# A change to a kernel

A Trainium2 kernel in raw Bass. Each change is traced through the code before it is run; then its result is given, and at the end why.

## The inputs

From the reference program:

~~~python
kernel_name = 'mk_conv_seq_d1_conv_nchw512_r2_c1aab3'
_drawn_inputs = setup_inputs
def setup_inputs(seed: int=0):
    np.random.seed(seed)
    _w = jnp.asarray
    def _rec_inputs():
        import jax
        import jax.numpy as jnp
        _gk = jax.random.key(seed)
        x = 7.22e-05 + 1 * jax.random.normal(jax.random.fold_in(_gk, 1), (4, 256, 32, 32), jnp.float32)
        return x
    x = _rec_inputs()
    def _L0_conv_setup():
        import jax, jax.numpy as jnp
        import numpy as np
        C = 256
        CQK = C // 8
        key = jax.random.key(seed)
        ks = jax.random.split(key, 7)
        s = 0.02
        x = jax.random.normal(ks[0], (4, C, 32, 32), dtype=jnp.float32)
        Wq = jax.random.normal(ks[1], (CQK, C), dtype=jnp.float32) * s
        bq = jnp.zeros((CQK,), dtype=jnp.float32)
        Wk = jax.random.normal(ks[2], (CQK, C), dtype=jnp.float32) * s
        bk = jnp.zeros((CQK,), dtype=jnp.float32)
        Wv = jax.random.normal(ks[3], (C, C), dtype=jnp.float32) * s
        bv = jnp.zeros((C,), dtype=jnp.float32)
        return {'x': x, 'Wq': Wq, 'bq': bq, 'Wk': Wk, 'bk': bk, 'Wv': Wv, 'bv': bv}
    _L0_conv_all = _L0_conv_setup()
    _L0_conv_in = {k: v for k, v in _L0_conv_all.items() if k in ('Wq', 'bq', 'Wk', 'bk', 'Wv', 'bv')}
    del _L0_conv_all
    return {'x': x, 'L0_conv_Wq': _L0_conv_in['Wq'], 'L0_conv_bq': _L0_conv_in['bq'], 'L0_conv_Wk': _L0_conv_in['Wk'], 'L0_conv_bk': _L0_conv_in['bk'], 'L0_conv_Wv': _L0_conv_in['Wv'], 'L0_conv_bv': _L0_conv_in['bv']}
def setup_inputs(seed=0):
    import zlib
    import numpy as np
    out = dict(_drawn_inputs(seed))
    spreads = {'L0_conv_bq': (0.0, 0.8), 'L0_conv_bk': (0.0, 0.8), 'L0_conv_bv': (0.0, 0.1)}
    factors = {'L0_conv_Wq': 4.268, 'L0_conv_Wk': 4.042, 'L0_conv_Wv': 3.241}
    for name, (base, spread) in spreads.items():
        noise = np.random.default_rng([zlib.crc32(name.encode()), seed]).standard_normal(out[name].shape)
        drawn = base * np.exp(spread * noise) if base else spread * noise
        out[name] = jnp.asarray(drawn.astype(out[name].dtype))
    for name, factor in factors.items():
        out[name] = (out[name] * factor).astype(out[name].dtype)
    return out
~~~

## The kernel

This version passes the check below.

~~~python
from contextlib import ExitStack
import concourse.bass as bass
from concourse import mybir
def nonlocal_attention(nc, x, wqk_t, bias_qk, wv_t, bv, out):
    fp32 = mybir.dt.float32
    fp32r = mybir.dt.float32r
    ALU = mybir.AluOpType
    ACT = mybir.ActivationFunctionType
    AX = mybir.AxisListType
    P = 128
    BATCH, C, N = x.shape
    CQK = C // 8
    CT = C // P
    HALF = N // 2
    JT = N // P
    TH = JT // 2
    VT = HALF // C
    PER = 2 * JT
    RING = 8
    AHEAD = 2
    SHIFT = 3 * CQK
    K_A = SHIFT
    K_B = SHIFT + 2
    DMA = 16
    LOAD_PRODUCTS = 8
    WAIT_PRODUCTS = 8
    HI, LO = 0, 1
    QUARTER = N // 4
    LOW, FIRST_LOW = 0, 1
    LOW_BLOCKS = {LOW: (1, 3), FIRST_LOW: (1, 2, 3)}
    CUT_BY_ACT = (0, 9, 11)
    SPLIT_BY_POOL = (0, 9, 11, 13)
    S, QK, V, ROW = "scores", "project q, k", "project v", "shifts to rows"
    FRONT = {0: (S, 6, 0), 1: (S, 7, 0), 2: (QK, 0, 1), 3: (QK, 1, 1),
             7: (S, 0, 1), 8: (S, 1, 1), 9: (S, 2, 1), 10: (S, 3, 1), 11: (V, 0, 1),
             12: (S, 4, 1), 14: (S, 5, 1), 15: (V, 1, 1)}
    SLOT = {item[:2]: n % 2 for n, item in enumerate(FRONT.values())}
    ROWS = {5: (ROW, 1, 0), 13: (ROW, 0, 1)}
    CUT_X = (5, 6, 7, 8)
    SPLIT_X = 12
    x_v = x.rearrange("b (t p) n -> b p t n", p=P)
    out_v = out.rearrange("b (t p) n -> b p t n", p=P)
    ctx = ExitStack()
    with ctx:
        def sb(name, shape, dt=fp32):
            return ctx.enter_context(nc.sbuf_tensor(name, shape, dt))
        def sem(name):
            return ctx.enter_context(nc.semaphore(name))
        x_sb = sb("x_sb", [P, BATCH, CT, N])
        x_hi = sb("x_hi", [P, 2, CT, N], fp32r)
        x_lo = sb("x_lo", [P, 2, CT, N], fp32r)
        wqk = sb("wqk", [P, CT, P])
        wqk_hi = sb("wqk_hi", [P, CT, P], fp32r)
        wqk_lo = sb("wqk_lo", [P, CT, P], fp32r)
        wqk_pair = sb("wqk_pair", [P, CT, P], fp32r)
        qk_rest = sb("qk_rest", [P, N])
        wv = sb("wv", [P, CT, C])
        wv_hi = sb("wv_hi", [P, CT, C], fp32r)
        wv_lo = sb("wv_lo", [P, CT, C], fp32r)
        bias = sb("bias", [P, 2])
        lo_rows = sb("lo_rows", [P, 2])
        lo_bias = sb("lo_bias", [P, 2])
        idle = sb("idle", [P, HALF], mybir.dt.bfloat16)
        bv_sb = sb("bv_sb", [P, CT])
        eye = sb("eye", [P, P])
        eye_r = sb("eye_r", [P, P], fp32r)
        ones = sb("ones", [P, N])
        qk_cut = sb("qk_cut", [P, N], fp32r)
        qk_parts = sb("qk_parts", [P, N], fp32r)
        q_a = sb("q_a", [P, N], fp32r)
        k_a = sb("k_a", [P, N], fp32r)
        q_b = sb("q_b", [P, N], fp32r)
        k_b = sb("k_b", [P, N], fp32r)
        v_hi = sb("v_hi", [P, JT, C], fp32r)
        v_lo = sb("v_lo", [P, JT, C], fp32r)
        dump = sb("dump", [P, 2, N])
        negmax = sb("negmax", [P, JT])
        rowsum = sb("rowsum", [P, JT])
        logsum = sb("logsum", [P, JT])
        shift = sb("shift", [P, JT])
        shift_parts = sb("shift_parts", [P, JT, 2], fp32r)
        w_full = sb("w_full", [P, RING, HALF])
        w_hi = sb("w_hi", [P, RING, HALF], fp32r)
        w_lo = sb("w_lo", [P, RING, HALF], fp32r)
        o_sb = sb("o_sb", [P, 2, CT, HALF])
        acc = ctx.enter_context(nc.psum_tensor("acc", [P, CT, HALF], fp32))
        st = ctx.enter_context(nc.psum_tensor("st", [P, 2, HALF], fp32))
        slot = [ctx.enter_context(nc.psum_tensor(f"slot{i}", [P, N], fp32)) for i in range(2)]
        x0_in = [sem(f"x0_in{i}") for i in range(4)]
        x1_in = sem("x1_in")
        x_in = sem("x_in")
        wqk_in = sem("wqk_in")
        wv_in = sem("wv_in")
        bias_in = sem("bias_in")
        bv_in = sem("bv_in")
        consts = sem("consts")
        eye_made = sem("eye_made")
        ones_put = sem("ones_put")
        wcut = sem("wcut")
        wsplit = sem("wsplit")
        pair_made = sem("pair_made")
        qk_rested = sem("qk_rested")
        wv_split = sem("wv_split")
        x0_cut = sem("x0_cut")
        x0_split = sem("x0_split")
        x1_cut = sem("x1_cut")
        x1_split = sem("x1_split")
        x_cut = sem("x_cut")
        x_split = sem("x_split")
        q_put = sem("q_put")
        q_hi_put = [sem("q_hi_put0"), sem("q_hi_put1")]
        k_lo_put = sem("k_lo_put")
        k_hi_put = sem("k_hi_put")
        qk_ready = sem("qk_ready")
        qk_cut_done = sem("qk_cut_done")
        qk_split = sem("qk_split")
        qa_in = [sem("qa_in0"), sem("qa_in1")]
        ka_in = [sem("ka_in0"), sem("ka_in1")]
        qb_in = [sem("qb_in0"), sem("qb_in1")]
        q_dup_in = [sem("q_dup_in0"), sem("q_dup_in1")]
        k_dup_in = [sem("k_dup_in0"), sem("k_dup_in1")]
        kb_in = [sem("kb_in0"), sem("kb_in1")]
        scores_ready = sem("scores_ready")
        negmax_ready = sem("negmax_ready")
        rowsum_ready = sem("rowsum_ready")
        logsum_ready = sem("logsum_ready")
        shift_full = sem("shift_full")
        shift_cut = sem("shift_cut")
        shift_ready = sem("shift_ready")
        row_ready = sem("row_ready")
        row_put = sem("row_put")
        v_ready = sem("v_ready")
        v_cut = sem("v_cut")
        v_split = sem("v_split")
        st_ready = sem("st_ready")
        exp_done = sem("exp_done")
        w_cut_act = sem("w_cut_act")
        w_cut_dve = sem("w_cut_dve")
        w_split_pool = sem("w_split_pool")
        w_split_dve = sem("w_split_dve")
        av_done = sem("av_done")
        acc0_ready = sem("acc0_ready")
        acc_read = sem("acc_read")
        out_sent = [sem("out_sent0"), sem("out_sent1")]
        PRE = RING
        def cols(h):
            return slice(h * HALF, (h + 1) * HALF)
        def front(s, more):
            what, k, image = (FRONT | ROWS).get(s, (None, 0, 0))
            return (what, k, image) if image == 0 or more else (None, 0, 0)
        def place(s, b):
            return b + s // PER, s % PER // JT, s % JT
        def quarter(i):
            return slice(i * QUARTER, (i + 1) * QUARTER)
        def flat(banks):
            return banks[:, :, :].rearrange("p i n -> p (i n)")
        FIRST_HOME = {0: flat(acc), 1: slot[0][:, :], 2: flat(st), 3: flat(acc), 4: slot[1][:, :], 5: slot[0][:, :]}
        def s_home(t, first):
            return FIRST_HOME[t] if first else slot[SLOT[S, t]][:, :]
        def v_home(i, first):
            if first:
                return (slot[1][:, cols(1)], slot[0][:, cols(0)], st[:, 1, :], acc[:, 0, :])[i]
            return slot[SLOT[V, i // 2]][:, cols(i % 2)]
        def made(mine, b, tile):
            return len(mine) * (b + tile // PER) + sum(j <= tile % PER for j in mine)
        def last_ring(mine):
            return sum(j >= PER - RING for j in mine)
        CUT_BY_DVE = [j for j in range(PER) if j not in CUT_BY_ACT]
        SPLIT_BY_DVE = [j for j in range(PER) if j not in SPLIT_BY_POOL]
        def wait_w_cut(engine, b, tile):
            if tile % PER in CUT_BY_ACT:
                engine.wait_ge(w_cut_act, made(CUT_BY_ACT, b, tile))
            else:
                engine.wait_ge(w_cut_dve, made(CUT_BY_DVE, b, tile))
        def wait_w_split(engine, b, tile):
            if tile % PER in SPLIT_BY_POOL:
                engine.wait_ge(w_split_pool, last_ring(SPLIT_BY_POOL) + made(SPLIT_BY_POOL, b, tile))
            else:
                engine.wait_ge(w_split_dve, last_ring(SPLIT_BY_DVE) + made(SPLIT_BY_DVE, b, tile))
        def blocks(engine, dst, row, src_row, h, done):
            engine.dma_start(dst[row * CQK:(row + 1) * CQK, cols(h)].bitcast(fp32),
                             qk_parts[src_row * CQK:(src_row + 1) * CQK, cols(h)].bitcast(fp32)).then_inc(done, DMA)
        block = ctx.enter_context(nc.Block())
        @block.sync
        def _(sp):
            for h in range(2):
                sp.sem_inc(out_sent[h], 1)
            sp.dma_start(wqk[:, :, :], wqk_t.rearrange("(t p) m -> p t m", p=P)).then_inc(wqk_in, DMA)
            for i in range(4):
                sp.dma_start(x_sb[:, 0, :, quarter(i)], x_v[0, :, :, quarter(i)]).then_inc(x0_in[i], DMA)
            sp.dma_start(wv[:, :, :], wv_t.rearrange("(t p) m -> p t m", p=P)).then_inc(wv_in, DMA)
            sp.dma_start(x_sb[:, 1, :, :], x_v[1]).then_inc(x1_in, DMA)
            def first_stacks(b):
                sp.wait_ge(scores_ready, JT * b)
                for h in range(2):
                    sp.wait_ge(kb_in[h], DMA * b)
                    sp.wait_ge(qb_in[h], DMA * b)
                for h in range(2):
                    sp.wait_ge(qk_cut_done, 2 * b + h + 1)
                    blocks(sp, k_a, 0, 1, h, ka_in[h])
                    blocks(sp, q_a, 0, 0, h, qa_in[h])
                    sp.wait_ge(qk_split, 2 * b + h - 1)
                    blocks(sp, k_a, 1, 3, h, ka_in[h])
                    blocks(sp, q_a, 2, 2, h, qa_in[h])
            def second_stack(dst, src, h, done):
                sp.dma_start(dst[0:SHIFT, cols(h)].bitcast(fp32), src[0:SHIFT, cols(h)].bitcast(fp32)).then_inc(done, DMA)
            for h in range(2):
                sp.wait_ge(k_lo_put, h + 1)
                sp.wait_ge(k_hi_put, h + 1)
                second_stack(k_b, k_a, h, kb_in[h])
                sp.wait_ge(q_put, h + 1)
                sp.wait_ge(q_hi_put[h], 1)
                second_stack(q_b, q_a, h, qb_in[h])
            for b in range(2, BATCH):
                sp.dma_start(x_sb[:, b, :, :], x_v[b]).then_inc(x_in, DMA)
                sp.wait_ge(x_in, DMA * (b - 1))
            def send(b, h):
                sp.wait_ge(acc_read, 2 * (2 * b + h) + 4)
                sp.dma_start(out_v[b, :, :, cols(h)], o_sb[:, h, :, :]).then_inc(out_sent[h], DMA)
            for b in range(BATCH - 1):
                first_stacks(b + 1)
                sp.wait_ge(st_ready, PER * b + JT)
                sp.wait_ge(qa_in[0], 2 * DMA * (b + 1))
                sp.wait_ge(q_dup_in[0], DMA * (b + 1))
                second_stack(q_b, q_a, 0, qb_in[0])
                send(b, 0)
                sp.wait_ge(st_ready, PER * b + JT + TH)
                sp.wait_ge(ka_in[0], 2 * DMA * (b + 1))
                sp.wait_ge(k_dup_in[0], DMA * (b + 1))
                second_stack(k_b, k_a, 0, kb_in[0])
                sp.wait_ge(st_ready, PER * b + PER)
                sp.wait_ge(ka_in[1], 2 * DMA * (b + 1))
                sp.wait_ge(k_dup_in[1], DMA * (b + 1))
                second_stack(k_b, k_a, 1, kb_in[1])
                sp.wait_ge(qa_in[1], 2 * DMA * (b + 1))
                sp.wait_ge(q_dup_in[1], DMA * (b + 1))
                second_stack(q_b, q_a, 1, qb_in[1])
                send(b, 1)
            send(BATCH - 1, 0)
            for c in range(CT):
                sp.wait_ge(acc_read, 4 * BATCH + 1 + c)
                sp.dma_start(out_v[BATCH - 1, :, c, cols(1)], o_sb[:, 1, c, :]).then_inc(out_sent[1], DMA)
            for h in range(2):
                sp.wait_ge(out_sent[h], DMA * (BATCH + h) + 1)
        @block.gpsimd
        def _(pool):
            if last_ring(SPLIT_BY_POOL):
                pool.sem_inc(w_split_pool, last_ring(SPLIT_BY_POOL))
            pool.dma_start(bias[:, :], bias_qk).then_inc(bias_in, DMA)
            nc.gpsimd.memset(eye[:, :], 0.0).then_inc(eye_made, 1)
            pool.wait_ge(eye_made, 1)
            nc.gpsimd.affine_select(out=eye[:, :], in_=eye[:, :], compare_op=ALU.not_equal, fill=1.0,
                                    base=0, pattern=[[-1, P]], channel_multiplier=1).then_inc(eye_made, 1)
            pool.wait_ge(wsplit, 1)
            for half, parts in enumerate((wqk_hi, wqk_lo)):
                nc.gpsimd.tensor_copy(
                    wqk_pair[:, :, half * 2 * CQK:(half + 1) * 2 * CQK].rearrange("p c (g r) -> p c g r", g=2),
                    parts[:, :, :].bitcast(fp32).rearrange("p c (g d r) -> p c g d r", g=2, d=2)[:, :, :, 0, :],
                ).then_inc(pair_made, 1)
            pool.wait_ge(wcut, 2)
            nc.gpsimd.tensor_tensor(wv_lo[:, :, :], wv[:, :, :], wv_hi[:, :, :].bitcast(fp32),
                                    ALU.subtract).then_inc(wv_split, 1)
            pool.dma_start(bv_sb[:, :], bv).then_inc(bv_in, DMA)
            def split_w(b, tile):
                if tile % PER not in SPLIT_BY_POOL:
                    return
                n, j = PER * b + tile, tile % JT
                pool.wait_ge(exp_done, n + 1)
                wait_w_cut(pool, b, tile)
                pool.wait_ge(av_done, n + 1)
                nc.gpsimd.tensor_tensor(w_lo[:, j % RING, :], w_full[:, j % RING, :],
                                        w_hi[:, j % RING, :].bitcast(fp32), ALU.subtract).then_inc(w_split_pool, 1)
            def prepare_x1(i):
                if i == 0:
                    pool.wait_ge(x1_in, DMA)
                nc.gpsimd.tensor_copy(x_hi[:, 1, :, quarter(i)], x_sb[:, 1, :, quarter(i)]).then_inc(x1_cut, 1)
                pool.wait_ge(x1_cut, i + 1)
                nc.gpsimd.tensor_tensor(x_lo[:, 1, :, quarter(i)], x_sb[:, 1, :, quarter(i)],
                                        x_hi[:, 1, :, quarter(i)].bitcast(fp32), ALU.subtract).then_inc(x1_split, 1)
            for i in range(3):
                prepare_x1(i)
            for j in range(AHEAD):
                split_w(0, j)
            prepare_x1(3)
            def second_blocks(b, h):
                pool.wait_ge(scores_ready, JT * b)
                pool.wait_ge(kb_in[h], DMA * b)
                pool.wait_ge(qb_in[h], DMA * b)
                pool.wait_ge(qk_cut_done, 2 * b + h + 1)
                blocks(pool, k_a, 2, 1, h, k_dup_in[h])
                blocks(pool, q_a, 1, 0, h, q_dup_in[h])
            for b in range(BATCH):
                for tile in range(AHEAD if b == 0 else 0, PER):
                    if tile == AHEAD and b + 1 < BATCH:
                        for h in range(2):
                            second_blocks(b + 1, h)
                    split_w(b, tile)
        @block.scalar
        def _(act):
            act.preload_act_table_set("natural_log_exp_and_others")
            act.wait_ge(consts, 2)
            nc.scalar.activation(k_b[SHIFT:K_B, :], ones[SHIFT:K_B, :], ACT.Copy).then_inc(ones_put, 1)
            act.wait_ge(wqk_in, DMA)
            nc.scalar.activation(wqk_hi[:, :, :], wqk[:, :, :], ACT.Copy).then_inc(wcut, 1)
            for i in range(4):
                act.wait_ge(x0_in[i], DMA)
                nc.scalar.activation(x_hi[:, 0, :, quarter(i)], x_sb[:, 0, :, quarter(i)], ACT.Copy).then_inc(x0_cut, 1)
            def cut_qk(b, h, low=LOW):
                act.wait_ge(qk_ready, 2 * b + h + 1)
                if b:
                    act.wait_ge(qb_in[h], DMA * b)
                    act.wait_ge(kb_in[h], DMA * b)
                    nc.scalar.activation(qk_parts[0:2 * CQK, cols(h)], slot[SLOT[QK, h]][0:2 * CQK, 0:HALF],
                                         ACT.Identity, bias=bias[0:2 * CQK, 1:2]).then_inc(qk_cut_done, 1)
                    return
                nc.scalar.activation(qk_cut[:, cols(h)], slot[SLOT[QK, h]][:, 0:HALF], ACT.Identity,
                                     bias=lo_bias[:, low:low + 1],
                                     scale=lo_rows[:, low:low + 1]).then_inc(qk_cut_done, 1)
            def sum_exp(b, t, first=False):
                act.wait_ge(negmax_ready, JT * b + t + 1)
                if first and t in (2, 3):
                    act.wait_ge(rowsum_ready, t - 1)
                nc.scalar.activation(dump[:, t % 2, :], s_home(t, first), ACT.Exp,
                                     bias=negmax[:, t:t + 1], accum_out=rowsum[:, t:t + 1]).then_inc(rowsum_ready, 1)
            def log_sums(b, h):
                act.wait_ge(rowsum_ready, JT * b + TH * h + TH)
                nc.scalar.activation(logsum[:, TH * h:TH * h + TH], rowsum[:, TH * h:TH * h + TH],
                                     ACT.Ln).then_inc(logsum_ready, 1)
            def put_rows(b, h):
                act.wait_ge(row_ready, 2 * b + h + 1)
                nc.scalar.activation(q_b[SHIFT:K_B, cols(h)], st[0:2, 0, :], ACT.Copy).then_inc(row_put, 1)
            def cut_v(b, i, first=False):
                act.wait_ge(v_ready, 4 * b + i + 1)
                if not first:
                    act.wait_ge(av_done, PRE + PER * (b - 1) + JT + VT * i + VT)
                nc.scalar.activation(v_hi[:, VT * i:VT * i + VT, :],
                                     v_home(i, first).rearrange("p (j c) -> p j c", c=C), ACT.Copy).then_inc(v_cut, 1)
            def exp(b, tile):
                n, j = PER * b + tile, tile % JT
                act.wait_ge(st_ready, n + 1)
                if tile % PER in CUT_BY_ACT:
                    act.wait_ge(av_done, n + 1)
                    nc.scalar.activation(w_hi[:, j % RING, :], st[:, j % 2, :], ACT.Exp).then_inc(w_cut_act, 1)
                wait_w_split(act, b, tile - RING)
                nc.scalar.activation(w_full[:, j % RING, :], st[:, j % 2, :], ACT.Exp).then_inc(exp_done, 1)
            def cut_x(b, i):
                if i == 0:
                    act.wait_ge(x_in, DMA * (b - 1))
                    act.wait_ge(v_ready, 4 * (b - 1))
                nc.scalar.activation(x_hi[:, b % 2, :, quarter(i)], x_sb[:, b, :, quarter(i)],
                                     ACT.Copy).then_inc(x_cut, 1)
            def put_k_hi(h):
                act.wait_ge(qk_cut_done, h + 1)
                nc.scalar.activation(k_a[0:2 * CQK, cols(h)], qk_cut[2 * CQK:4 * CQK, cols(h)].bitcast(fp32),
                                     ACT.Copy).then_inc(k_hi_put, 1)
            act.wait_ge(wsplit, 2)
            cut_qk(0, 0, FIRST_LOW)
            put_k_hi(0)
            cut_qk(0, 1, FIRST_LOW)
            act.wait_ge(q_put, 1)
            nc.scalar.activation(q_a[2 * CQK:3 * CQK, cols(0)], q_a[0:CQK, cols(0)].bitcast(fp32),
                                 ACT.Copy).then_inc(q_hi_put[0], 1)
            put_k_hi(1)
            act.wait_ge(wv_in, DMA)
            nc.scalar.activation(wv_hi[:, :, :], wv[:, :, :], ACT.Copy).then_inc(wcut, 1)
            act.wait_ge(eye_made, 2)
            nc.scalar.activation(eye_r[:, :], eye[:, :], ACT.Copy).then_inc(wcut, 1)
            for t in range(TH):
                sum_exp(0, t, True)
            log_sums(0, 0)
            cut_v(0, 0, True)
            cut_v(0, 1, True)
            put_rows(0, 0)
            cut_v(0, 2, True)
            cut_v(0, 3, True)
            exp(0, 0)
            sum_exp(0, TH, True)
            exp(0, 1)
            sum_exp(0, TH + 1, True)
            def turn(b, more):
                for s in range(PER):
                    if s + AHEAD < PER or more:
                        exp(b, s + AHEAD)
                    if s in CUT_X and b + 2 < BATCH:
                        cut_x(b + 2, CUT_X.index(s))
                    what, k, image = front(s, more)
                    if what == ROW:
                        put_rows(b + image, k)
                    what, t, image = front(s - 1, more)
                    if what == S:
                        sum_exp(b + image, t)
                        if t % TH == TH - 1:
                            log_sums(b + image, t // TH)
                    what, k, image = front(s, more)
                    if what == QK:
                        cut_qk(b + 1, k)
                    if what == V:
                        for i in (2 * k, 2 * k + 1):
                            cut_v(b + 1, i)
            for b in range(BATCH):
                turn(b, b + 1 < BATCH)
        @block.vector
        def _(dve):
            dve.sem_inc(w_split_dve, last_ring(SPLIT_BY_DVE))
            nc.vector.memset(idle[:, :], 0.0).then_inc(consts, 1)
            nc.vector.memset(ones[SHIFT:SHIFT + 32, :], 1.0).then_inc(consts, 1)
            for low, blocks in LOW_BLOCKS.items():
                for row in range(4):
                    nc.vector.memset(lo_rows[row * CQK:(row + 1) * CQK, low:low + 1],
                                     float(row in blocks)).then_inc(consts, 1)
            dve.wait_ge(wcut, 1)
            nc.vector.tensor_tensor(wqk_lo[:, :, :], wqk[:, :, :], wqk_hi[:, :, :].bitcast(fp32),
                                    ALU.subtract).then_inc(wsplit, 1)
            dve.wait_ge(bias_in, DMA)
            dve.wait_ge(consts, 10)
            nc.vector.tensor_scalar(lo_bias[:, :], lo_rows[:, :], bias[:, 0:1], None, ALU.mult).then_inc(wsplit, 1)
            for i in range(4):
                dve.wait_ge(x0_cut, i + 1)
                nc.vector.tensor_tensor(x_lo[:, 0, :, quarter(i)], x_sb[:, 0, :, quarter(i)],
                                        x_hi[:, 0, :, quarter(i)].bitcast(fp32), ALU.subtract).then_inc(x0_split, 1)
            def split_x(b, i):
                dve.wait_ge(x_cut, 4 * (b - 2) + i + 1)
                nc.vector.tensor_tensor(x_lo[:, b % 2, :, quarter(i)], x_sb[:, b, :, quarter(i)],
                                        x_hi[:, b % 2, :, quarter(i)].bitcast(fp32), ALU.subtract).then_inc(x_split, 1)
            def split_block(dst, h, rows):
                return nc.vector.scalar_tensor_tensor(
                    out=dst, in0=slot[SLOT[QK, h]][rows, 0:HALF], scalar=bias[rows, 0:1],
                    in1=qk_cut[rows, cols(h)].bitcast(fp32), op0=ALU.add, op1=ALU.subtract)
            def put_k_lo(h):
                dve.wait_ge(qk_cut_done, h + 1)
                split_block(k_a[2 * CQK:3 * CQK, cols(h)], h, slice(3 * CQK, 4 * CQK)).then_inc(k_lo_put, 1)
            def put_q(h):
                dve.wait_ge(qk_cut_done, h + 1)
                split_block(q_a[0:2 * CQK, cols(h)], h, slice(0, 2 * CQK)).then_inc(q_put, 1)
            def split_qk(b, h):
                dve.wait_ge(qk_cut_done, 2 * b + h + 1)
                nc.vector.scalar_tensor_tensor(
                    out=qk_rest[2 * CQK:P, cols(h)], in0=slot[SLOT[QK, h]][0:2 * CQK, 0:HALF],
                    scalar=bias[0:2 * CQK, 1:2], in1=qk_parts[0:2 * CQK, cols(h)].bitcast(fp32),
                    op0=ALU.add, op1=ALU.subtract).then_inc(qk_rested, 1)
            def add_rest(b, h):
                dve.wait_ge(qk_rested, 2 * b + h - 1)
                nc.vector.tensor_tensor(qk_parts[2 * CQK:P, cols(h)], slot[SLOT[QK, h]][2 * CQK:P, 0:HALF],
                                        qk_rest[2 * CQK:P, cols(h)], ALU.add).then_inc(qk_split, 1)
            def row_max(b, t, first=False):
                dve.wait_ge(scores_ready, JT * b + t + 1)
                nc.vector.tensor_reduce(out=negmax[:, t:t + 1], in_=s_home(t, first),
                                        op=ALU.max, axis=AX.X, negate=True).then_inc(negmax_ready, 1)
            def shifts(b, h):
                part = slice(TH * h, TH * h + TH)
                dve.wait_ge(logsum_ready, 2 * b + h + 1)
                nc.vector.tensor_tensor(shift[:, part], negmax[:, part], logsum[:, part],
                                        ALU.subtract).then_inc(shift_full, 1)
                dve.wait_ge(shift_full, 2 * b + h + 1)
                nc.vector.tensor_copy(shift_parts[:, part, HI], shift[:, part]).then_inc(shift_cut, 1)
                dve.wait_ge(shift_cut, 2 * b + h + 1)
                nc.vector.tensor_tensor(shift_parts[:, part, LO], shift[:, part],
                                        shift_parts[:, part, HI].bitcast(fp32), ALU.subtract).then_inc(shift_ready, 1)
            def split_v(b, i, first=False):
                dve.wait_ge(v_cut, 4 * b + i + 1)
                nc.vector.tensor_tensor(v_lo[:, VT * i:VT * i + VT, :],
                                        v_home(i, first).rearrange("p (j c) -> p j c", c=C),
                                        v_hi[:, VT * i:VT * i + VT, :].bitcast(fp32), ALU.subtract).then_inc(v_split, 1)
            def cut_w(b, tile):
                if tile % PER in CUT_BY_ACT:
                    return
                n, j = PER * b + tile, tile % JT
                dve.wait_ge(exp_done, n + 1)
                dve.wait_ge(av_done, n + 1)
                nc.vector.tensor_copy(w_hi[:, j % RING, :], w_full[:, j % RING, :]).then_inc(w_cut_dve, 1)
            def split_w(b, tile):
                if tile % PER in SPLIT_BY_POOL:
                    return
                n, j = PER * b + tile, tile % JT
                dve.wait_ge(exp_done, n + 1)
                wait_w_cut(dve, b, tile)
                dve.wait_ge(av_done, n + 1)
                nc.vector.tensor_tensor(w_lo[:, j % RING, :], w_full[:, j % RING, :],
                                        w_hi[:, j % RING, :].bitcast(fp32), ALU.subtract).then_inc(w_split_dve, 1)
            def finish(b, h, c):
                if c == 0:
                    dve.wait_ge(acc0_ready, 2 * b + h + 1)
                    dve.wait_ge(out_sent[h], DMA * b + 1)
                else:
                    dve.wait_ge(av_done, PRE + PER * b + JT * h + JT)
                nc.vector.scalar_tensor_tensor(out=o_sb[:, h, c, :], in0=acc[:, c, :], scalar=bv_sb[:, c:c + 1],
                                               in1=x_sb[:, b, c, cols(h)], op0=ALU.add, op1=ALU.add).then_inc(acc_read, 1)
            put_q(0)
            put_k_lo(0)
            put_k_lo(1)
            for t in range(TH):
                row_max(0, t, True)
            put_q(1)
            dve.wait_ge(q_put, 2)
            nc.vector.tensor_copy(q_a[2 * CQK:3 * CQK, cols(1)],
                                  q_a[0:CQK, cols(1)].bitcast(fp32)).then_inc(q_hi_put[1], 1)
            shifts(0, 0)
            for i in range(4):
                split_v(0, i, True)
                if i == 1:
                    row_max(0, TH, True)
            row_max(0, TH + 1, True)
            dve.wait_ge(bv_in, DMA)
            for j in range(AHEAD):
                cut_w(0, j)
                split_w(0, j)
            def turn(b, more):
                for s in range(PER):
                    what, k, image = front(s - 1, more)
                    before, t, its = front(s - 2, more)
                    summed = before == S and t % TH == TH - 1
                    if s == SPLIT_X and b + 2 < BATCH:
                        for i in range(4):
                            split_x(b + 2, i)
                    if summed:
                        shifts(b + its, t // TH)
                    ahead = s + AHEAD < PER or more
                    if s % JT == JT - 1:
                        for c in range(CT):
                            finish(b, s // JT, c)
                    if ahead:
                        cut_w(b, s + AHEAD)
                    if what == QK:
                        split_qk(b + 1, k)
                    if ahead:
                        split_w(b, s + AHEAD)
                    if what == QK:
                        add_rest(b + 1, k)
                    if what == V:
                        for i in (2 * k, 2 * k + 1):
                            split_v(b + 1, i)
                    what, k, image = front(s, more)
                    if what == S:
                        row_max(b + image, k)
                    if s == PER - 1 and more:
                        for i in (2, 3):
                            split_v(b + 1, i)
            for b in range(BATCH):
                turn(b, b + 1 < BATCH)
        @block.tensor
        def _(pe):
            pe.sem_inc(av_done, PRE)
            pe.sem_inc(acc_read, 2)
            def group(dst, terms):
                for i, (lhs, rhs) in enumerate(terms):
                    last = nc.tensor.matmul(dst, lhs, rhs, start=(i == 0), stop=(i == len(terms) - 1))
                return last
            def project_qk(b, h):
                if b == 1:
                    pe.wait_ge(x1_split, 2 * h + 2)
                else:
                    pe.wait_ge(x_split, 4 * (b - 2) + 2 * h + 2)
                pe.wait_ge(rowsum_ready, JT * b - 1 + h)
                pe.wait_ge(pair_made, 2)
                home = slot[SLOT[QK, h]]
                def both_halves(c):
                    return nc.tensor.matmul(home[:, 0:HALF], wqk_pair[:, c, :], x_hi[:, b % 2, c, cols(h)],
                                            start=(c == 0), stop=(c == CT - 1))
                both_halves(0)
                for c in range(CT):
                    nc.tensor.matmul(home[0:2 * CQK, 0:HALF], wqk_pair[:, c, 0:2 * CQK],
                                     x_lo[:, b % 2, c, cols(h)], start=False, stop=False)
                both_halves(CT - 1).then_inc(qk_ready, 1)
            def first_project_qk(i):
                x = quarter(i)
                dst = slot[SLOT[QK, i // 2]][:, i % 2 * QUARTER:(i % 2 + 1) * QUARTER]
                if i == 0:
                    pe.wait_ge(wcut, 1)
                pe.wait_ge(x0_cut, i + 1)
                for c in range(CT):
                    nc.tensor.matmul(dst, wqk_hi[:, c, :], x_hi[:, 0, c, x], start=(c == 0), stop=False)
                if i == 0:
                    pe.wait_ge(wsplit, 1)
                for c in range(CT):
                    nc.tensor.matmul(dst, wqk_lo[:, c, :], x_hi[:, 0, c, x], start=False, stop=False)
                pe.wait_ge(x0_split, i + 1)
                for c in range(CT):
                    last = nc.tensor.matmul(dst, wqk_hi[:, c, :], x_lo[:, 0, c, x], start=False, stop=(c == CT - 1))
                if i % 2 == 1:
                    last.then_inc(qk_ready, 1)
            def scores(b, t):
                if t == 0:
                    pe.wait_ge(qa_in[0], 2 * DMA * b)
                    pe.wait_ge(ka_in[0], 2 * DMA * b)
                    pe.wait_ge(ka_in[1], 2 * DMA * b)
                    pe.wait_ge(q_dup_in[0], DMA * b)
                    pe.wait_ge(k_dup_in[0], DMA * b)
                    pe.wait_ge(k_dup_in[1], DMA * b)
                elif t in (2, 3):
                    pe.wait_ge(rowsum_ready, JT * b + t - 1)
                elif t in (4, 6):
                    pe.wait_ge(rowsum_ready, JT * b + t)
                if t == TH:
                    pe.wait_ge(qa_in[1], 2 * DMA * b)
                    pe.wait_ge(q_dup_in[1], DMA * b)
                if t in (5, 7):
                    pe.wait_ge(v_split, 4 * b + t - 3)
                for h in range(2):
                    last = nc.tensor.matmul(s_home(t, False)[:, cols(h)], q_a[0:K_A, t * P:(t + 1) * P],
                                            k_a[0:K_A, cols(h)], start=True, stop=True)
                last.then_inc(scores_ready, 1)
            def first_scores(t):
                for h in range(2):
                    if t == 0:
                        pe.wait_ge(k_lo_put, h + 1)
                        pe.wait_ge(k_hi_put, h + 1)
                    if t == 0 and h == 0:
                        pe.wait_ge(q_put, 1)
                        pe.wait_ge(q_hi_put[0], 1)
                    if t == 3 and h == 0:
                        pe.wait_ge(rowsum_ready, 1)
                    if t == 4 and h == 0:
                        pe.wait_ge(q_put, 2)
                        pe.wait_ge(q_hi_put[1], 1)
                    if t in (4, 5) and h == 0:
                        pe.wait_ge(v_split, t - 3)
                    last = nc.tensor.matmul(s_home(t, True)[:, cols(h)], q_a[0:K_A, t * P:(t + 1) * P],
                                            k_a[0:K_A, cols(h)], start=True, stop=True)
                last.then_inc(scores_ready, 1)
            def v_tile(b, t, first=False):
                px = slice(t * P, (t + 1) * P)
                terms = [(xs[:, b % 2, c, px], w[:, c, :]) for c in range(CT)
                         for xs, w in ((x_hi, wv_hi), (x_hi, wv_lo), (x_lo, wv_hi))]
                last = group(v_home(t // VT, first)[:, t % VT * C:(t % VT + 1) * C], terms)
                if t % VT == VT - 1:
                    last.then_inc(v_ready, 1)
            def project_v(b, g):
                pe.wait_ge(rowsum_ready, JT * b + 3 + 2 * g)
                for jj in range(TH):
                    v_tile(b, TH * g + jj)
            def rows(b, h, first=False):
                pe.wait_ge(shift_ready, 2 * b + h + 1)
                if first:
                    pe.wait_ge(wcut, 3)
                    pe.wait_ge(ones_put, 1)
                    pe.wait_ge(rowsum_ready, 3)
                else:
                    pe.wait_ge(exp_done, PER * b + JT * h - 1)
                for t in range(TH):
                    last = nc.tensor.matmul(st[0:2, 0, t * P:(t + 1) * P], shift_parts[:, TH * h + t, :],
                                            eye_r[:, :], start=True, stop=True)
                last.then_inc(row_ready, 1)
            def scores_t(b, h, j):
                if j == 0:
                    pe.wait_ge(row_put, 2 * b + h + 1)
                    pe.wait_ge(qb_in[h], DMA * (b + 1))
                    if h == 0:
                        pe.wait_ge(kb_in[0], DMA * (b + 1))
                if j == TH and h == 0:
                    pe.wait_ge(kb_in[1], DMA * (b + 1))
                nc.tensor.matmul(st[:, j % 2, :], k_b[0:K_B, j * P:(j + 1) * P], q_b[0:K_B, cols(h)],
                                 start=True, stop=True).then_inc(st_ready, 1)
            def weigh_v(b, h, j):
                n = PER * b + JT * h + j
                r = j % RING
                if h == 0 and j in (0, TH):
                    pe.wait_ge(v_split, 4 * b + 2 + j // VT)
                wait_w_cut(pe, b, JT * h + j)
                for c in range(CT):
                    ch = slice(c * P, (c + 1) * P)
                    if j == 0:
                        pe.wait_ge(acc_read, 2 * (2 * b + h) + c + 1)
                    for v in (v_hi, v_lo):
                        nc.tensor.matmul(acc[:, c, :], v[:, j, ch], w_hi[:, r, :],
                                         start=(j == 0 and v is v_hi), stop=False)
                    if j == JT - 1 and c == 0:
                        wait_w_split(pe, b, JT * h + j)
                        nc.tensor.matmul(acc[:, c, :], v_hi[:, j, ch], w_lo[:, r, :],
                                         start=False, stop=True).then_inc(acc0_ready, 1)
                wait_w_split(pe, b, JT * h + j)
                for c in range(1 if j == JT - 1 else 0, CT):
                    last = nc.tensor.matmul(acc[:, c, :], v_hi[:, j, c * P:(c + 1) * P], w_lo[:, r, :],
                                            start=False, stop=(j == JT - 1))
                last.then_inc(av_done, 1)
            def keep_busy(count):
                for i in range(count):
                    nc.tensor.matmul(st[:, 0, :], idle[:, 0:P], idle[:, :], start=True, stop=True)
            pe.wait_ge(consts, 1)
            keep_busy(LOAD_PRODUCTS)
            for i in range(4):
                first_project_qk(i)
            keep_busy(WAIT_PRODUCTS)
            for t in range(3):
                first_scores(t)
            pe.wait_ge(wv_split, 1)
            for t in range(2):
                v_tile(0, t, True)
            first_scores(3)
            pe.wait_ge(rowsum_ready, 2)
            for t in range(2, 4):
                v_tile(0, t, True)
            pe.wait_ge(rowsum_ready, 3)
            for t in range(4, 6):
                v_tile(0, t, True)
            pe.wait_ge(rowsum_ready, 4)
            v_tile(0, 6, True)
            rows(0, 0, True)
            first_scores(TH)
            v_tile(0, 7, True)
            scores_t(0, 0, 0)
            first_scores(TH + 1)
            pe.wait_ge(v_split, 3)
            scores_t(0, 0, 1)
            pe.wait_ge(v_split, 4)
            def turn(b, more):
                for s in range(PER):
                    if s + AHEAD < PER or more:
                        pe.wait_ge(exp_done, PER * b + s + AHEAD - 1)
                        scores_t(*place(s + AHEAD, b))
                    what, k, image = front(s, more)
                    if what == ROW:
                        rows(b + image, k)
                    weigh_v(b, s // JT, s % JT)
                    if what == S:
                        scores(b + image, k)
                    elif what == QK:
                        project_qk(b + 1, k)
                    elif what == V:
                        project_v(b + 1, k)
            for b in range(BATCH):
                turn(b, b + 1 < BATCH)
_OUT = (4, 256, 32, 32)
def kernel(x, L0_conv_Wq, L0_conv_bq, L0_conv_Wk, L0_conv_bk, L0_conv_Wv, L0_conv_bv):
    import numpy as np
    import concourse.bacc as bacc
    from concourse.bass_utils import run_bass_kernel_spmd
    x, wq, bq, wk, bk, wv, bv = (np.asarray(a) for a in (
        x, L0_conv_Wq, L0_conv_bq, L0_conv_Wk, L0_conv_bk, L0_conv_Wv, L0_conv_bv))
    images, channels = x.shape[:2]
    arrays = {
        "x": np.ascontiguousarray(x.reshape(images, channels, -1)),
        "wqk_t": np.ascontiguousarray(np.concatenate([wq, wq, wk, wk], axis=0).T),
        "bias_qk": np.ascontiguousarray(np.stack([np.concatenate([bq, bq, bk, bk]),
                                                  np.concatenate([bq, bk, bq, bk])], axis=1)),
        "wv_t": np.ascontiguousarray(wv.T),
        "bv": np.ascontiguousarray(bv.reshape(-1, 128).T),
    }
    nc = bacc.Bacc("TRN2", target_bir_lowering=False, num_devices=1)
    args = [nc.dram_tensor(n, a.shape, mybir.dt.from_np(a.dtype), kind="ExternalInput").ap() for n, a in arrays.items()]
    out = nc.dram_tensor("out", arrays["x"].shape, mybir.dt.float32, kind="ExternalOutput").ap()
    nonlocal_attention(nc, *args, out)
    r = run_bass_kernel_spmd(nc, [arrays], core_ids=[0])
    return r.results[0]["out"].reshape(x.shape)
~~~

## The check

Each version is built for the chip and then run in the instruction-level simulator with its race detector on. The run must end, and the outputs must be finite and agree with the reference within bounds. A version can fail by a data race, a semaphore race, a deadlock, NaN or inf, wrong values, a read of memory that it has not written, or a refusal by the build. The simulator fills memory that was never written with NaN and refuses most reads of bytes that still belong to an earlier tile.

## Change 1, to the kernel above

~~~diff
--- before.py
+++ after.py
@@ -17,6 +17,7 @@
     VT = HALF // C
     PER = 2 * JT
     RING = 8
+    TILES = BATCH * PER
     AHEAD = 2
     SHIFT = 3 * CQK
     K_A = SHIFT
@@ -141,6 +142,9 @@
         av_done = sem("av_done")
         acc0_ready = sem("acc0_ready")
         acc_read = sem("acc_read")
+        tail_ready = sem("tail_ready")
+        tail_read = sem("tail_read")
+        tail_sent = sem("tail_sent")
         out_sent = [sem("out_sent0"), sem("out_sent1")]
         PRE = RING
         def cols(h):
@@ -150,6 +154,9 @@
             return (what, k, image) if image == 0 or more else (None, 0, 0)
         def place(s, b):
             return b + s // PER, s % PER // JT, s % JT
+        TAIL = (slice(0, HALF - P), slice(HALF - P, HALF))
+        def tail_home(i):
+            return (acc[:, CT - 1, TAIL[0]], slot[0][:, 0:P])[i]
         def quarter(i):
             return slice(i * QUARTER, (i + 1) * QUARTER)
         def flat(banks):
@@ -237,11 +244,13 @@
                 second_stack(q_b, q_a, 1, qb_in[1])
                 send(b, 1)
             send(BATCH - 1, 0)
-            for c in range(CT):
-                sp.wait_ge(acc_read, 4 * BATCH + 1 + c)
-                sp.dma_start(out_v[BATCH - 1, :, c, cols(1)], o_sb[:, 1, c, :]).then_inc(out_sent[1], DMA)
+            sp.wait_ge(acc_read, 4 * BATCH - 1 + 2)
+            sp.dma_start(out_v[BATCH - 1, :, 0, cols(1)], o_sb[:, 1, 0, :]).then_inc(out_sent[1], DMA)
+            sp.wait_ge(tail_read, 1)
+            sp.dma_start(out_v[BATCH - 1, :, CT - 1, HALF:N - P], o_sb[:, 1, CT - 1, 0:HALF - P]).then_inc(tail_sent, DMA)
             for h in range(2):
-                sp.wait_ge(out_sent[h], DMA * (BATCH + h) + 1)
+                sp.wait_ge(out_sent[h], DMA * BATCH + 1)
+            sp.wait_ge(tail_sent, 2 * DMA)
         @block.gpsimd
         def _(pool):
             if last_ring(SPLIT_BY_POOL):
@@ -399,6 +408,8 @@
                             cut_v(b + 1, i)
             for b in range(BATCH):
                 turn(b, b + 1 < BATCH)
+            act.wait_ge(tail_read, 2)
+            act.dma_start(out_v[BATCH - 1, :, CT - 1, N - P:N], o_sb[:, 1, CT - 1, HALF - P:HALF]).then_inc(tail_sent, DMA)
         @block.vector
         def _(dve):
             dve.sem_inc(w_split_dve, last_ring(SPLIT_BY_DVE))
@@ -485,6 +496,13 @@
                     dve.wait_ge(av_done, PRE + PER * b + JT * h + JT)
                 nc.vector.scalar_tensor_tensor(out=o_sb[:, h, c, :], in0=acc[:, c, :], scalar=bv_sb[:, c:c + 1],
                                                in1=x_sb[:, b, c, cols(h)], op0=ALU.add, op1=ALU.add).then_inc(acc_read, 1)
+            def finish_tail(i):
+                dve.wait_ge(tail_ready, i + 1)
+                part = TAIL[i]
+                nc.vector.scalar_tensor_tensor(
+                    out=o_sb[:, 1, CT - 1, part], in0=tail_home(i), scalar=bv_sb[:, CT - 1:CT],
+                    in1=x_sb[:, BATCH - 1, CT - 1, HALF + part.start:HALF + part.stop],
+                    op0=ALU.add, op1=ALU.add).then_inc(tail_read, 1)
             put_q(0)
             put_k_lo(0)
             put_k_lo(1)
@@ -516,8 +534,12 @@
                         shifts(b + its, t // TH)
                     ahead = s + AHEAD < PER or more
                     if s % JT == JT - 1:
-                        for c in range(CT):
+                        last = PER * b + s == TILES - 1
+                        for c in range(CT - 1 if last else CT):
                             finish(b, s // JT, c)
+                        if last:
+                            for i in range(2):
+                                finish_tail(i)
                     if ahead:
                         cut_w(b, s + AHEAD)
                     if what == QK:
@@ -672,6 +694,38 @@
                     last = nc.tensor.matmul(acc[:, c, :], v_hi[:, j, c * P:(c + 1) * P], w_lo[:, r, :],
                                             start=False, stop=(j == JT - 1))
                 last.then_inc(av_done, 1)
+            def weigh_tail(j, i):
+                r = j % RING
+                ch = slice((CT - 1) * P, CT * P)
+                for v, w in ((v_hi, w_hi), (v_lo, w_hi), (v_hi, w_lo)):
+                    last = nc.tensor.matmul(tail_home(i), v[:, j, ch], w[:, r, TAIL[i]],
+                                            start=(j == 0 and v is v_hi and w is w_hi),
+                                            stop=(j == JT - 1 and w is w_lo))
+                if j == JT - 1:
+                    last.then_inc(tail_ready, 1)
+            def weigh_last(j):
+                n = TILES - JT + j
+                r = j % RING
+                wait_w_cut(pe, BATCH - 1, JT + j)
+                if j == 0:
+                    pe.wait_ge(acc_read, 4 * BATCH - 3 + 2)
+                    pe.wait_ge(rowsum_ready, JT * BATCH)
+                for v in (v_hi, v_lo):
+                    nc.tensor.matmul(acc[:, 0, :], v[:, j, 0:P], w_hi[:, r, :],
+                                     start=(j == 0 and v is v_hi), stop=False)
+                wait_w_split(pe, BATCH - 1, JT + j)
+                last = nc.tensor.matmul(acc[:, 0, :], v_hi[:, j, 0:P], w_lo[:, r, :],
+                                        start=False, stop=(j == JT - 1))
+                if j == JT - 1:
+                    last.then_inc(acc0_ready, 1)
+                if j == 0:
+                    pe.wait_ge(acc_read, 4 * BATCH - 2 + 2)
+                weigh_tail(j, 0)
+                if j < TH:
+                    weigh_tail(j, 1)
+                if j == JT - 1:
+                    for late in range(TH, JT):
+                        weigh_tail(late, 1)
             def keep_busy(count):
                 for i in range(count):
                     nc.tensor.matmul(st[:, 0, :], idle[:, 0:P], idle[:, :], start=True, stop=True)
@@ -710,7 +764,10 @@
                     what, k, image = front(s, more)
                     if what == ROW:
                         rows(b + image, k)
-                    weigh_v(b, s // JT, s % JT)
+                    if PER * b + s < TILES - JT:
+                        weigh_v(b, s // JT, s % JT)
+                    else:
+                        weigh_last(s % JT)
                     if what == S:
                         scores(b + image, k)
                     elif what == QK:
~~~

### Trace

1. The hunks, in order.
 - `TILES = BATCH * PER` is 64 (BATCH 4, PER 16, JT 8, HALF 512, N 1024).
 - Three semaphores: `tail_ready`, `tail_read`, `tail_sent`.
 - `TAIL` holds columns 0:384 and 384:512. `tail_home` is `acc[:, 1, 0:384]` or `slot[0][:, 0:128]`.
 - SP: the last output goes out as the c = 0 part plus columns 512:896 of c = 1, and the final waits change.
 - ACT: a final `dma_start` of columns 896:1024.
 - DVE: `finish_tail(i)`, and the last turn finishes only c = 0 before the two tails.
 - PE: `weigh_tail` and `weigh_last`, called for tiles 56..63 in place of `weigh_v`.

2. `weigh_last` drops `last.then_inc(av_done, 1)` for eight tiles. Does a waiter starve? `av_done` starts with `pe.sem_inc(av_done, PRE)`, 8, and tiles 0..55 add 56, so it ends at 64. The waits in `exp`, `cut_w` and both `split_w` are `n + 1`, at most 64 for n = 63. `finish(3, 0, 1)` waits for `PRE + PER * b + JT * h + JT` = 8 + 48 + 0 + 8 = 64, met by tile 55. `finish(3, 1, 1)` would have needed 72, and it is no longer issued. `cut_v` belongs to later images and does not occur in the last turn. No waiter is left over.

3. `acc_read` starts at 2 and the seven full (b, h) pairs add 14. `weigh_last(0)` waits for `4 * BATCH - 3 + 2` = 15 before writing bank c = 0. That is the thirteenth finish, `finish(3, 0, 0)`. It then waits for 16 before `weigh_tail(0, 0)` writes bank c = 1, which is `finish(3, 0, 1)`. The replaced code's `2 * (2 * b + h) + c + 1` gives 15 and 16 too. DVE issues both finishes at s = 7, after the cuts and splits of tile 8 at s = 6, so PE at s = 8 cannot block them. `send(3, 0)` waits for 16. The c = 0 send waits for `4 * BATCH - 1 + 2` = 17, which is 2 + 14 + 1. The counts agree.

4. Is `slot[0][:, 0:128]` free at tile 56? Numbering FRONT's items gives slot 0 to S6, QK0, S0, S2, V0 and S5. The final turn runs with `more` false, so only `(S, 6, 0)` and `(S, 7, 0)` remain. The last slot 0 use is therefore `scores(3, 6)`, read by `row_max(3, 6)` on DVE and `sum_exp(3, 6)` on ACT. `pe.wait_ge(rowsum_ready, JT * BATCH)` asks for 32, the increment of `sum_exp(3, 7)`. ACT is FIFO and `rowsum_ready` has no other source, so 32 includes (3, 6). Each `sum_exp` waits on `negmax_ready`, so the `row_max` read is ordered as well. V1's late `split_v` reads slot 1. V0's readers of slot 0 come before `scores(3, 5)` through its `v_split` wait. This closes.

5. Accumulation flags. The Trainium skill's PSUM page says `first_mm` clears the bits of the entire bank over the quadrants written, and that two groups open at once in one bank × quadrant cannot both use `first_mm`. Three groups are open here: acc bank 0 (512 columns), acc bank 1 (384 columns), and slot 0's first bank (128 columns). They occupy three different banks. In `weigh_tail`, `start` holds only for j = 0 with `v is v_hi and w is w_hi`, the first of three terms. The third term has w = `w_lo`, so it adds. `stop` falls at j = 7 with `w_lo`. For the slot group, j = 0..3 run in their own turns and `for late in range(TH, JT)` adds 4..7 at the end, which makes eight tiles, each once, with j = 0 first. For acc bank 1, all eight run in turn. Columns 384:512 of acc bank 1 keep old data but nothing reads them. The sums are complete.

6. Do the late products read weights still in the ring? Late tiles 4..7 use ring places 4..7 of tiles 60..63. No tile 64 exists, so no `exp`, `cut_w` or `split_w` writes those places again. `wait_w_cut` and `wait_w_split` for tiles 60..63 ran on PE in each `weigh_last(j)` before the late loop. `v_hi` and `v_lo` of image 3 are not replaced, as no image 4 exists. The `v_split` waits sit in `weigh_v` at h = 0, j = 0 and 4, which ran at tiles 48 and 52. This closes.

7. First, middle and last trips. j = 0: cut wait, acc_read 15, rowsum 32, two products to bank 0, split wait, one product, acc_read 16, then the two tails. j = 3: the same without the extra waits. j = 7: c = 0 ends with `acc0_ready`, making 7 + 1 = 8, which `finish(3, 1, 0)` awaits as 2·3 + 1 + 1 = 8. `weigh_tail(7, 0)` raises `tail_ready` to 1. The late loop's `weigh_tail(7, 1)` raises it to 2. `finish_tail(0)` and `finish_tail(1)` wait for 1 and 2. The TensorE page says matmuls complete in program order, so the increment on the last matmul covers the earlier ones.

8. Bank collision at the end: DVE reads acc bank 0 while PE writes acc bank 1, then reads acc bank 1 while PE writes slot 0's bank. `tail_ready` 1 comes after the last write to acc bank 1, and 2 after the last write to the slot. No bank is shared by the two engines at once.

9. `finish_tail` operands: `in0` is [128, 384] then [128, 128]. The output is `o_sb[:, 1, 1, part]`. `in1` covers `x_sb` columns 512:896 then 896:1024 of image 3. `bv_sb[:, 1:2]` is the scalar that `finish` uses for c = 1. One tensor input is PSUM, which the PSUM page permits on VectorE. Does a DMA still read the old `o_sb[:, 1]`? `finish(3, 1, 0)` earlier on DVE waits for `out_sent[1]` at 49, after the three sends of h = 1, each of both channel halves. This closes.

10. Output DMAs. SP sends c = 0, then waits `tail_read` 1 and sends 512:896. ACT waits `tail_read` 2 and sends 896:1024. Together with `send(3, 0)`, all columns are covered once and no destinations overlap. `out_sent[0]` ends at 1 + 4·16 = 65, and `out_sent[1]` at 1 + 3·16 + 16 = 65. Both waits are `DMA * BATCH + 1` = 65.

11. `tail_sent` receives 16 from a DMA on SP and 16 from one on ACT, not ordered with each other. Can a wait pass on the wrong one? The only wait is `2 * DMA` = 32, the whole total, so it needs both. The DMA page warns about an intermediate threshold shared by two flights, and no such threshold exists here. ACT as an issuer is one of the two HWDGE engines.

12. Deadlock. PE's tiles 56..63 need cuts and splits from DVE at steps up to s = 13, ACT, and Pool tiles 9, 11, 13 with `av_done` at most 62. DVE reaches the s = 15 waits after those. ACT's `tail_read` wait follows its last exponent. No cycle appears.

13. Forecast: the three items that could fail all close. The riskiest new access is the write into `slot[0][:, 0:128]`, closed by `pe.wait_ge(rowsum_ready, JT * BATCH)`. The small remaining doubt is the two-queue `tail_sent`, whose only wait asks for the full sum. The version should pass.

Verdict before the run: it passes the check (chance of passing: 91 in 100).

### Result

The version passed the check. It also gave the right result on a Trainium2 chip.

## Why change 1 passed

A near version failed with a data race:

~~~text
PsumBankConflict: PSUM bank conflict (core 0): DVE READ(acc) and the earlier PE WRITE(acc) both use PSUM bank 1, partitions 0-31, and nothing orders them: the earlier instruction is PE instruction #803 and engine DVE is only synchronized with PE instructions through #800.
Prior Instruction I-2524 :  PE Matmult out=[dt.float32@acc_set+768:[[1024, 128], [1, 256]]] in=[dt.float32r@w_lo_set+3840:[[4096, 128], [1, 256]], dt.float32r@v_hi_set+1920:[[2048, 128], [1, 128]]] start_tensor_calc=False stop_tensor_calc=True tile_size=(128, 128) tile_position=(0, 0)  update:S[tail_ready]++1
[cut]
~~~

From that version to this one (the hunks that bear on the fault; 5 others are left out):

~~~diff
--- before.py
+++ after.py
@@ -155,4 +155,7 @@
         def place(s, b):
             return b + s // PER, s % PER // JT, s % JT
+        TAIL = (slice(0, HALF - P), slice(HALF - P, HALF))
+        def tail_home(i):
+            return (acc[:, CT - 1, TAIL[0]], slot[0][:, 0:P])[i]
         def quarter(i):
             return slice(i * QUARTER, (i + 1) * QUARTER)
@@ -497,8 +499,9 @@
             def finish_tail(i):
                 dve.wait_ge(tail_ready, i + 1)
-                part = quarter(i)
+                part = TAIL[i]
                 nc.vector.scalar_tensor_tensor(
-                    out=o_sb[:, 1, CT - 1, part], in0=acc[:, CT - 1, part], scalar=bv_sb[:, CT - 1:CT],
-                    in1=x_sb[:, BATCH - 1, CT - 1, quarter(2 + i)], op0=ALU.add, op1=ALU.add).then_inc(tail_read, 1)
+                    out=o_sb[:, 1, CT - 1, part], in0=tail_home(i), scalar=bv_sb[:, CT - 1:CT],
+                    in1=x_sb[:, BATCH - 1, CT - 1, HALF + part.start:HALF + part.stop],
+                    op0=ALU.add, op1=ALU.add).then_inc(tail_read, 1)
             put_q(0)
             put_k_lo(0)
@@ -687,14 +690,4 @@
                         nc.tensor.matmul(acc[:, c, :], v_hi[:, j, ch], w_lo[:, r, :],
                                          start=False, stop=True).then_inc(acc0_ready, 1)
-                if last_tile:
-                    ch = slice((CT - 1) * P, CT * P)
-                    for i in range(2):
-                        part = quarter(i)
-                        for v, w in ((v_hi, w_hi), (v_lo, w_hi), (v_hi, w_lo)):
-                            last = nc.tensor.matmul(acc[:, CT - 1, part], v[:, j, ch], w[:, r, part],
-                                                    start=False, stop=(w is w_lo),
-                                                    skip_group_check=(i == 1))
-                        last.then_inc(tail_ready, 1)
-                    return
                 wait_w_split(pe, b, JT * h + j)
                 for c in range(1 if j == JT - 1 else 0, CT):
@@ -702,4 +695,36 @@
                                             start=False, stop=(j == JT - 1))
                 last.then_inc(av_done, 1)
+            def weigh_tail(j, i):
+                r = j % RING
+                ch = slice((CT - 1) * P, CT * P)
+                for v, w in ((v_hi, w_hi), (v_lo, w_hi), (v_hi, w_lo)):
+                    last = nc.tensor.matmul(tail_home(i), v[:, j, ch], w[:, r, TAIL[i]],
+                                            start=(j == 0 and v is v_hi and w is w_hi),
+                                            stop=(j == JT - 1 and w is w_lo))
+                if j == JT - 1:
+                    last.then_inc(tail_ready, 1)
+            def weigh_last(j):
+                n = TILES - JT + j
+                r = j % RING
+                wait_w_cut(pe, BATCH - 1, JT + j)
+                if j == 0:
+                    pe.wait_ge(acc_read, 4 * BATCH - 3 + 2)
+                    pe.wait_ge(rowsum_ready, JT * BATCH)
+                for v in (v_hi, v_lo):
+                    nc.tensor.matmul(acc[:, 0, :], v[:, j, 0:P], w_hi[:, r, :],
+                                     start=(j == 0 and v is v_hi), stop=False)
+                wait_w_split(pe, BATCH - 1, JT + j)
+                last = nc.tensor.matmul(acc[:, 0, :], v_hi[:, j, 0:P], w_lo[:, r, :],
+                                        start=False, stop=(j == JT - 1))
+                if j == JT - 1:
+                    last.then_inc(acc0_ready, 1)
+                if j == 0:
+                    pe.wait_ge(acc_read, 4 * BATCH - 2 + 2)
+                weigh_tail(j, 0)
+                if j < TH:
+                    weigh_tail(j, 1)
+                if j == JT - 1:
+                    for late in range(TH, JT):
+                        weigh_tail(late, 1)
             def keep_busy(count):
                 for i in range(count):
~~~

The risk is in the tail, where DVE starts on the first part of channel half c = 1 while PE still computes the second. The rule, from the Trainium skill's PSUM page, is that two engines must not use one bank × quadrant at once, even in disjoint columns.

`return (acc[:, CT - 1, TAIL[0]], slot[0][:, 0:P])[i]` keeps it. Part 0 sits in acc's second bank, and part 1 in the first bank of `slot[0]`. In the last trip `weigh_tail(j, 0)` raises `tail_ready` to 1 as the last write to the acc bank. The late loop then writes only the slot, and `finish_tail(0)` can read acc beside it.

The near version used `acc[:, CT - 1, part]` for both parts, columns 0:256 and 256:512 of one bank. Its message names a DVE read of acc and PE's I-2524 at `acc_set+768`, which is 512 + 256: the second part, with the `tail_ready` update. DVE was synchronized only through PE #800, and the write is #803, three matmuls later, matching one part's three products.

Borrowing the slot is safe because `pe.wait_ge(rowsum_ready, JT * BATCH)`, 32, puts its first write after the last scores' readers.

The trace in hindsight. The forecast was right. Step 8 decided it: acc's second bank receives no write after `tail_ready` reaches 1, which is exactly what the near version violated. Step 4 closed the other risk, reuse of `slot[0]`, with 32 score tiles summed before the first write.

Recounted: `av_done` ends at 8 + 56 = 64, `acc_read` reaches 16 before the last half and 17 for the c = 0 send, `out_sent` ends at 65 for each half, and `tail_sent` at 32.

The doubt kept in step 13, the two-queue `tail_sent`, is settled by the simulator's pass for the checker, and the chip gave the right result. No step rested on left-out lines.

To carry over. When a PSUM result is split so that VectorE can read one part while TensorE still writes the other, check that the parts lie in different banks, since disjoint columns of one bank still conflict. For a borrowed bank, find the wait that puts its last readers before the first new matmul.
